# A change to a kernel

A Trainium2 kernel in raw Bass. Each change is traced through the code before it is run; then its result is given, and at the end why.

## The inputs

From the reference program:

~~~python
kernel_name = 'mk_adj_resnorm_d1_adj_r2_7f86a3'
~~~

The reference program's inputs, by name, type and shape:

~~~text
x: float32 [4096, 128]
adj: float32 [4096, 4096]
L0_gnn_gat_W: float32 [3, 128, 128]
L0_gnn_gat_a: float32 [3, 256, 1]
L0_gnn_edge_Wih: float32 [384, 128]
L0_gnn_edge_Whh: float32 [384, 128]
L0_gnn_edge_bih: float32 [384]
L0_gnn_edge_bhh: float32 [384]
L0_gnn_node_Wih: float32 [384, 128]
L0_gnn_node_Whh: float32 [384, 128]
L0_gnn_node_bih: float32 [384]
L0_gnn_node_bhh: float32 [384]
~~~

## The kernel

This version passes the check below. Parts that the changes do not touch are left out, as marked.

~~~python
import itertools
import numpy as np
from contextlib import ExitStack
import concourse.bass as bass
import concourse.mybir as mybir
P = 128
N = 4096
T = N // P
HEADS = 3
G3 = 3 * P
ALPHA = 0.2
NEG_INF = -9.0e15
EPS = 1e-5
KC = 9
SLOTS = 4 * KC
RND = 5
SEG = N // 4
CAND = 32
GT = 4
NG = T // GT
CH = GT * KC
Q = 32
GP = GT * P
ROW = P + 4
# ... lines 25 to 29 left out
ALU = mybir.AluOpType
ACT = mybir.ActivationFunctionType
AX = mybir.AxisListType
def build(nc, d, out):
    ctx = ExitStack()
    with ctx:
        def sb(name, shape, dt=fp32):
            return ctx.enter_context(nc.sbuf_tensor(name, shape, dt))
        def pb(name, shape, dt=fp32):
            return ctx.enter_context(nc.psum_tensor(name, shape, dt))
        def sem(name):
            return ctx.enter_context(nc.semaphore(name))
        e_dram = nc.dram_tensor("e_rows", (2 * HEADS, N), fp32, kind="Internal").ap()
        table = nc.dram_tensor("table", (N + 1, ROW), fp32, kind="Internal").ap()
        TX = sb("TX", [P, T, ROW])
        X = TX[:, :, 0:P]
        ST = sb("ST", [P, N])
        NST = sb("NST", [P, N])
        E6 = sb("E6", [P, T, 2 * HEADS])
        diag = sb("diag", [P, T])
        W = sb("W", [P, HEADS, P])
        WT = sb("WT", [P, HEADS, P])
        a12 = sb("a12", [P, 2 * HEADS])
        U = sb("U", [P, 4 * HEADS])
        Wi = sb("Wi", [P, 2, G3])
        Wh = sb("Wh", [P, 2, G3])
        bT = sb("bT", [P, 4, 3])
        gb = sb("gb", [P, 2, 4])
        ones = sb("ones", [P, P])
# ... lines 59 to 66 left out
        AV = sb("AV", [P, NG, SLOTS])
        MB = sb("MB", [P, NG, 4, SLOTS])
        IDX = sb("IDX", [P, NG, CH])
        TG = sb("TG", [P, NG, CH])
# ... lines 71 to 74 left out
        chk = sb("chk", [P, 6])
        flag = sb("flag", [1, 1], i32)
        V = sb("V", [P, GT, CAND])
        I = sb("I", [P, GT, CAND], u32)
        K = sb("K", [P, GT * CAND])
        K0 = sb("K0", [P, GT * CAND])
        Ks = sb("Ks", [P, GT * CAND], u32)
        KK = sb("KK", [P, 2, GT * CAND], u32)
        QK = sb("QK", [P, 2, 2, 4, CAND])
        S = sb("S", [P, 2, 8 * RND])
        Ku = sb("Ku", [P, 2, SLOTS], u32)
        F = sb("F", [P, 4, SLOTS])
        MH = sb("MH", [P, 4, SLOTS])
        QF = sb("QF", [P, 3, GT, KC])
        HS = sb("HS", [P, 2, P])
        EQ = sb("EQ", [P, HEADS, SLOTS])
        ER = sb("ER", [P, 4 * HEADS, SLOTS])
        sm = sb("sm", [P, 3, 4 * HEADS])
        MN = sb("MN", [P, 4, SLOTS])
        WH = sb("WH", [P, HEADS, SLOTS])
        WQ = [sb(f"WQ{i}", [P, GT, KC, HEADS]) for i in range(2)]
# ... lines 96 to 100 left out
        def tick_cell():
            n = next(cells)
            return tick[:, n:n + 1]
        arena = sb("arena", [P, 7 * N + 256])
        def at(start, size):
            assert start + size <= 7 * N + 256
            return arena[:, start:start + size]
        A = [at(r * N, N) for r in range(4)]
# ... lines 109 to 118 left out
        NS = at(at4, HEADS * GP).rearrange("p (h i) -> p h i", h=HEADS)
        SN = at(at4 + HEADS * GP, GP)
        SC1 = [NST[:, k * GP:(k + 1) * GP] for k in range(6)]
# ... lines 122 to 128 left out
        xg = [sb(f"xg{i}", [P, GP]) for i in range(2)]
        at5 = at4 + (HEADS + 7) * GP
        gs = at(at5, GP)
# ... lines 132 to 135 left out
        GR = pb("GR", [P, 4, GP])
        B = [pb(f"B{i}", [P, 4 * P]) for i in range(4)] + [GR[:, 0, :]]
        s_load = sem("s_load")
        s_c = sem("s_c")
        s_cb = sem("s_cb")
        s_u = sem("s_u")
        s_ue = sem("s_ue")
# ... lines 143 to 146 left out
        fe, fn, gf = ({k: sem(pre + k) for k in ("gates", "tanh", "pre", "n", "new", "chain")} for pre in ("fe_", "fn_", "gf_"))
        y, gy = ({k: sem(pre + k) for k in ("sum", "tr", "y", "sq", "norm", "out0", "out1", "chain")} for pre in ("y_", "gy_"))
        s_wsum, s_sn, s_oh2, s_d2a = map(sem, ("s_wsum", "s_sn", "s_oh2", "s_d2a"))
        a_in = [sem(f"a_in{r}") for r in range(4)]
        h_in = [sem(f"h_in{r}") for r in range(2)]
        h2_in = [sem(f"h2_in{r}") for r in range(2)]
        s_max, s_scan, s_chk, s_sel, s_idx, s_mm, s_hev, s_e, s_score, s_zero, s_tab, s_ok, s_okm, s_flag = map(sem, (
            "s_max", "s_scan", "s_chk", "s_sel", "s_idx", "s_mm", "s_hev", "s_e", "s_score", "s_zero", "s_tab", "s_ok", "s_okm", "s_flag"))
        s_half = sem("s_half")
        x_in = [sem(f"x_in{i}") for i in range(2)]
# ... lines 157 to 163 left out
        LOADS = 16 * 14
        def arrived_x(eng, n, par):
            eng.wait_ge(x_in[par], (n - par) * 8 + 16)
        def arrived(eng, G, par):
            eng.wait_ge(h2_in[par], (G - par) * (8 * CH) + 16 * CH)
        def gates(pe, s, n, k, src, x):
            pe.wait_ge(s["pre"], n + 1)
            for b in range(2):
                nc.tensor.matmul(GR[:, b, :], Wi[:, k, b * P:(b + 1) * P], src, start=True, stop=False)
                nc.tensor.matmul(GR[:, b, :], Wh[:, k, b * P:(b + 1) * P], x, start=False, stop=True)
            nc.tensor.matmul(GR[:, 2, :], Wi[:, k, 2 * P:], src, start=True, stop=True)
            nc.tensor.matmul(GR[:, 3, :], Wh[:, k, 2 * P:], x, start=True, stop=True).then_inc(s["gates"], 1)
        def gates_act(act, s, n, k, sc, for_pool=False):
            act.wait_ge(s["gates"], n + 1)
            act.wait_ge(s["new"], n + 1)
            nc.scalar.activation(sc[0], GR[:, 0, :], ACT.Tanh, scale=0.5, bias=gb[:, k, 0:1])
            last = nc.scalar.activation(sc[1], GR[:, 1, :], ACT.Tanh, scale=0.5, bias=gb[:, k, 1:2])
            if for_pool:
                last.then_inc(s["chain"], 1)
                act.wait_ge(s["chain"], n + 1)
                nc.scalar.activation(sc[1], sc[1], ACT.Identity, scale=0.5, bias=half[:, 0:1])
                nc.scalar.activation(sc[3], GR[:, 2, :], ACT.Identity, bias=gb[:, k, 2:3])
            nc.scalar.activation(sc[2], GR[:, 3, :], ACT.Identity, scale=0.5, bias=gb[:, k, 3:4]).then_inc(s["tanh"], 1)
        def cand_act(act, s, n, k, sc, for_pool=False):
            act.wait_ge(s["pre"], n + 2)
            if for_pool:
                nc.scalar.activation(sc[5], sc[4], ACT.Tanh).then_inc(s["n"], 1)
            else:
                nc.scalar.activation(sc[5], sc[4], ACT.Tanh, bias=gb[:, k, 2:3]).then_inc(s["n"], 1)
        def cand_dve(dve, s, n, sc):
            dve.wait_ge(s["tanh"], n + 1)
            nc.vector.scalar_tensor_tensor(sc[4], sc[0], 1.0, sc[2], ALU.add, ALU.mult).then_inc(s["chain"], 1)
            dve.wait_ge(s["chain"], 3 * n + 1)
            nc.vector.tensor_tensor(sc[4], sc[4], GR[:, 2, :], ALU.add).then_inc(s["pre"], 1)
        def new_dve(dve, s, n, sc, x, dest):
            dve.wait_ge(s["n"], n + 1)
            nc.vector.tensor_tensor(sc[4], x, sc[5], ALU.subtract).then_inc(s["chain"], 1)
            dve.wait_ge(s["chain"], 3 * n + 2)
            nc.vector.scalar_tensor_tensor(sc[4], sc[1], 1.0, sc[4], ALU.add, ALU.mult).then_inc(s["chain"], 1)
            dve.wait_ge(s["chain"], 3 * n + 3)
            nc.vector.scalar_tensor_tensor(dest, sc[4], 0.5, sc[5], ALU.mult, ALU.add).then_inc(s["new"], 1)
        def sum_dve(dve, s, n, G, node, made):
            dve.wait_ge(*made)
            nc.vector.tensor_tensor(gs, node, ST[:, bass.ds(G * GP, GP)], ALU.add).then_inc(s["sum"], 1)
        def back_pe(pe, s, n):
            pe.wait_ge(s["sum"], n + 1)
            pe.wait_ge(s["y"], n + 1)
            for r in range(GT):
                last = nc.tensor.transpose(B[3][:, r * P:(r + 1) * P], gs[:, r * P:(r + 1) * P], ident[:, :])
            last.then_inc(s["tr"], 1)
        def y_dve(dve, s, n, G):
            dve.wait_ge(s["tr"], n + 1)
            dve.wait_ge(s["norm"], n + 1)
            for r in range(GT):
                last = nc.vector.scalar_tensor_tensor(yc[:, r, :], B[3][:, r * P:(r + 1) * P], diag[:, bass.ds(G * GT + r, 1)],
                                                      TX[:, bass.ds(G * GT + r, 1), 0:P].rearrange("p a f -> p (a f)"), ALU.mult, ALU.add)
            last.then_inc(s["chain"], 1)
            dve.wait_ge(s["chain"], 3 * n + 1)
            nc.vector.memset(tick_cell(), 0.0)
            for r in range(GT):
                last = nc.vector.bn_stats(st6[:, r, :], yc[:, r, :])
            last.then_inc(s["chain"], 1)
            dve.wait_ge(s["chain"], 3 * n + 2)
            nc.vector.memset(tick_cell(), 0.0)
            for r in range(GT):
                last = nc.vector.bn_aggr(mv[:, r, :], st6[:, r, :])
            last.then_inc(s["y"], 1)
        def dev_act(act, s, n):
            act.wait_ge(s["y"], n + 2)
            nc.scalar.activation(rstd[:, :], mv[:, :, 1], ACT.Sqrt, bias=eps[:, 0:1]).then_inc(s["sq"], 1)
        def norm_dve(dve, s, n, par, stored):
            dve.wait_ge(s["sq"], n + 1)
            nc.vector.reciprocal(rstd[:, :], rstd[:, :]).then_inc(s["chain"], 1)
            dve.wait_ge(s["chain"], 3 * n + 3)
            dve.wait_ge(s[f"out{par}"], 16 * (stored + 1))
            for r in range(GT):
                last = nc.vector.tensor_scalar(yo[par][:, r, :], yc[:, r, :], mv[:, r, 0:1], rstd[:, r:r + 1], ALU.subtract, ALU.mult)
            last.then_inc(s["norm"], 1)
        def store(sp, s, n, par):
            sp.wait_ge(s["norm"], n + 2)
            sp.dma_start(out.rearrange("(t p) f -> p t f", p=P)[:, bass.ds(n * GT, GT), :], yo[par]).then_inc(s[f"out{par}"], 16)
        def rest(eng, run):
            eng.wait_ge(s_flag, 1)
            with eng.If(eng.value_load(flag[0:1, 0:1], min_val=0, max_val=1) > 0):
                run()
        @block.sync
        def _(sp):
            with nc.allow_non_contiguous_dma(reason="small"):
                sp.dma_start(TX[:, :, 0:P], d["x1"][1:N + 1, :].rearrange("(t p) f -> p t f", p=P)).then_inc(s_load, 16)
                sp.dma_start(iota[:, :], d["iota"]).then_inc(s_load, 16)
                sp.dma_start(W[:, :, :], d["gatW"]).then_inc(s_load, 16)
                sp.dma_start(WT[:, :, :], d["gatWT"]).then_inc(s_load, 16)
                sp.dma_start(a12[:, :], d["a12"]).then_inc(s_load, 16)
                sp.dma_start(diag[:, :], d["diag"]).then_inc(s_load, 16)
                sp.dma_start(Wi[:, :, :], d["Wi"]).then_inc(s_load, 16)
                sp.dma_start(Wh[:, :, :], d["Wh"]).then_inc(s_load, 16)
                sp.dma_start(bT[:, :, :], d["b"]).then_inc(s_load, 16)
                sp.dma_start(ident[:, :], d["ident"]).then_inc(s_load, 16)
                sp.dma_start(rq[:, :], d["rq"]).then_inc(s_load, 16)
                sp.dma_start(bounds[:, :, :], d["bounds"]).then_inc(s_load, 16)
                sp.dma_start(seg1[:, :], d["seg1"]).then_inc(s_load, 16)
                sp.dma_start(dkey[:, :], d["dkey"]).then_inc(s_load, 16)
            def load_adj(G):
                for r in range(GT):
                    t = G * GT + r
                    sp.wait_ge(s_scan, t + 1)
                    sp.wait_ge(s_chk, t + 1)
                    sp.dma_start(A[r], d["adj"][bass.ds(t * P, P), :]).then_inc(a_in[r], 16)
            def load_x(G, par, done):
                sp.wait_ge(done, G + 1)
                sp.dma_start(xg[par][:, :], d["xT"][:, bass.ds(G * GP, GP)]).then_inc(x_in[par], 16)
            load_adj(0)
            with sp.Fori(0, NG // 2 - 1) as it:
                for u in range(2):
                    load_adj(it * 2 + 1 + u)
                    load_x(it * 2 + u, u, fe["new"])
            load_adj(NG - 1)
            load_x(NG - 2, 0, fe["new"])
            load_x(NG - 1, 1, fe["new"])
            sp.wait_ge(s_zero, 1)
            sp.dma_start(table[0:1, :], zrow[0:1, :]).then_inc(s_tab, 16)
            sp.wait_ge(s_score, 1)
            for k in range(4):
                sp.dma_start(table[1 + k * 8 * P:1 + (k + 1) * 8 * P, :].rearrange("(t p) f -> p t f", p=P), TX[:, k * 8:(k + 1) * 8, :]).then_inc(s_tab, 16)
            sp.wait_ge(fe["new"], NG + 2)
            load_x(0, 0, fn["new"])
            load_x(1, 1, fn["new"])
            with sp.Fori(1, NG // 2) as it:
                for u in range(2):
                    load_x(it * 2 + u, u, fn["new"])
                    store(sp, y, it * 2 + u - 2, u)
            store(sp, y, NG - 2, 0)
# ... lines 296 to 298 left out
            def general():
# ... lines 300 to 305 left out
                with nc.allow_non_contiguous_dma(reason="the scores as rows"):
                    for k in range(2 * HEADS):
                        sp.dma_start(e_dram[k, :].rearrange("(t p) -> p t", p=P), E6[:, :, k]).then_inc(g["eg"], 16)
                sp.wait_ge(g["eg"], 16 * 2 * HEADS)
                with sp.Fori(0, T) as t:
                    sp.wait_ge(g["w"], t * HEADS + 1)
                    sp.dma_start(gA[:, :], d["adj"][bass.ds(t * P, P), :]).then_inc(g["a"], 16)
                    for h in range(HEADS):
                        sp.wait_ge(g["att"], t * HEADS + h + 1)
                        sp.dma_start(gEp[:, :], e_dram[h:h + 1, :].to_broadcast([P, N])).then_inc(g["ep"], 16)
                        sp.dma_start(gEm[:, :], e_dram[HEADS + h:HEADS + h + 1, :].to_broadcast([P, N])).then_inc(g["ep"], 16)
                with sp.Fori(0, NG) as G:
                    sp.wait_ge(gf["new"], G * 2 + 1)
                    sp.dma_start(xg[0][:, :], d["xT"][:, bass.ds(G * GP, GP)]).then_inc(gx_in, 16)
                    store(sp, gy, G, 0)
                sp.wait_ge(gy["out0"], 16 * (NG + 1))
            rest(sp, general)
        @block.gpsimd
        def _(pool):
            nc.gpsimd.memset(ones[:, :], 1.0).then_inc(s_c, 1)
            nc.gpsimd.memset(eps[:, :], EPS).then_inc(s_c, 1)
            nc.gpsimd.memset(half[:, :], 0.5).then_inc(s_c, 1)
            pool.sem_inc(fe["pre"], 1)
            pool.sem_inc(fe["new"], 2)
            nc.gpsimd.memset(TX[:, :, P:], 0.0).then_inc(s_c, 1)
            nc.gpsimd.memset(ptick[:, :], 0.0).then_inc(s_carry, 1)
            nc.gpsimd.memset(zrow[:, :], 0.0).then_inc(s_zero, 1)
            pool.wait_ge(s_zero, 1)
            last_row = pool.to_reg(N)
            def carry(n):
                pool.wait_ge(s_carry, n + 1)
                nc.gpsimd.tensor_tensor(ptick[0:1, 1:2], ptick[0:1, 0:1], ptick[0:1, 0:1], ALU.add).then_inc(s_carry, 1)
            def tt(o, a, b, op, s):
                return nc.gpsimd.tensor_tensor(o, a, b, op).then_inc(s, 1)
            def cand_pool(n):
                pool.wait_ge(fe["tanh"], n + 1)
                tt(SC1[4], SC1[0], SC1[2], ALU.mult, s_pool)
                pool.wait_ge(s_pool, n * 4 + 1)
                tt(SC1[4], SC1[4], SC1[2], ALU.add, s_pool)
                pool.wait_ge(s_pool, n * 4 + 2)
                tt(SC1[4], SC1[4], SC1[3], ALU.add, fe["pre"])
            def new_pool(n, par):
                pool.wait_ge(fe["n"], n + 1)
                tt(SC1[4], xg[par][:, :], SC1[5], ALU.subtract, s_pool)
                pool.wait_ge(s_pool, n * 4 + 3)
                tt(SC1[4], SC1[4], SC1[1], ALU.mult, s_pool)
                pool.wait_ge(s_pool, n * 4 + 4)
                tt(ST[:, bass.ds(n * GP, GP)], SC1[4], SC1[5], ALU.add, fe["new"])
            def gather1(G, par, edge):
                pool.wait_ge(s_idx, G + 1)
                for r in range(GT):
                    pool.wait_ge(s_mm, G * GT + r + 7)
                    carry(G * GT + r)
                    for c in range(KC):
                        n = r * KC + c
                        pool.indirect_dma_start(HG1[r % 2][:, c, :], None, d["x1"], bass.IndirectOffsetOnAxis(idx[par][:, n:n + 1], axis=0),
                                                bounds_check=last_row, oob_is_err=False).then_inc(h_in[r % 2], 16)
                    if edge and r == 0:
                        cand_pool(G - 1)
                    if edge and r == 1:
                        new_pool(G - 1, 1 - par)
            gather1(0, 0, False)
            with pool.Fori(0, NG // 2 - 1) as it:
                gather1(it * 2 + 1, 1, True)
                gather1(it * 2 + 2, 0, True)
            gather1(NG - 1, 1, True)
            cand_pool(NG - 1)
            new_pool(NG - 1, 1)
            pool.wait_ge(s_mm, T + 8)
            with pool.Fori(0, NG // 2) as it:
                for par in range(2):
                    G = it * 2 + par
                    pool.wait_ge(s_num, G * GT + 1)
                    pool.wait_ge(s_tab, 16 * 5)
                    nc.gpsimd.tensor_copy(idx[par][:, :], IDX[:, bass.ds(G, 1), :].rearrange("p a c -> p (a c)")).then_inc(s_pidx, 1)
                    pool.wait_ge(s_pidx, G + 1)
                    for r in range(GT):
                        pool.wait_ge(s_num, G * GT + r + 1)
                        carry(G * GT + r + T)
                        for n in range(r * KC, (r + 1) * KC):
# ... lines 386 to 388 left out
        def _(dve):
            dve.sem_inc(g["w"], 1)
            dve.sem_inc(g["att"], 1)
            for s in (y, gy):
                dve.sem_inc(s["y"], 1)
                dve.sem_inc(s["norm"], 1)
            for s in (fn, gf):
                dve.sem_inc(s["pre"], 1)
            dve.sem_inc(fn["new"], 2)
            dve.sem_inc(gf["new"], 1)
            dve.sem_inc(y["out0"], 16)
            dve.sem_inc(y["out1"], 16)
            dve.sem_inc(gy["out0"], 16)
            dve.sem_inc(s_scan, 4)
            dve.sem_inc(g["ed"], 1)
            dve.wait_ge(s_load, LOADS)
            for k in range(2):
                nc.vector.tensor_tensor(gb[:, k, 0:2], bT[:, 2 * k, 0:2], bT[:, 2 * k + 1, 0:2], ALU.add).then_inc(s_cb, 1)
                nc.vector.tensor_copy(gb[:, k, 2:3], bT[:, 2 * k, 2:3]).then_inc(s_cb, 1)
                nc.vector.tensor_scalar(gb[:, k, 3:4], bT[:, 2 * k + 1, 2:3], 0.5, None, ALU.mult).then_inc(s_cb, 1)
            dve.wait_ge(s_cb, 6)
            nc.vector.tensor_scalar(gb[:, :, 0:2], gb[:, :, 0:2], 0.5, None, ALU.mult).then_inc(s_cb, 1)
            dve.wait_ge(s_u, 1)
            for k, o in ((0, 0), (3, 3), (6, 3), (9, 0)):
                last = nc.vector.tensor_copy(U[:, k:k + 3], B[2][:, o:o + 3])
            last.then_inc(s_ue, 1)
            def chain(sem, base):
                count = [0]
                def done(ins, wait=True):
                    ins.then_inc(sem, 1)
                    count[0] += 1
                    if wait:
                        dve.wait_ge(sem, base + count[0])
                return done, count
            def carry():
                nc.vector.memset(tick_cell(), 0.0)
            SEL = 65
            def select(it, par):
                G = it * 2 + par
# ... lines 428 to 438 left out
                KF = KK[:, :, :].bitcast(fp32)
# ... lines 440 to 488 left out
            with dve.Fori(0, NG // 2) as it:
                for par in range(2):
                    for r in range(GT):
                        t = it * 2 * GT + par * GT + r
                        dve.wait_ge(a_in[r], 16 * (it * 2 + par + 1))
                        carry()
                        for s in range(4):
                            last = nc.vector.max(V[:, r, 8 * s:8 * s + 8], A[r][:, s * SEG:(s + 1) * SEG])
                        last.then_inc(s_max, 1)
                        dve.wait_ge(s_max, t + 1)
                        carry()
                        for s in range(4):
                            last = nc.vector.max_index(I[:, r, 8 * s:8 * s + 8], V[:, r, 8 * s:8 * s + 8], A[r][:, s * SEG:(s + 1) * SEG])
                        last.then_inc(s_scan, 1)
                    dve.wait_ge(s_scan, it * 2 * GT + (par + 1) * GT + 4)
                    select(it, par)
            dve.wait_ge(s_chk, T + 4)
            done, count = chain(s_ok, 0)
            done(nc.vector.tensor_reduce(chk[:, 0:1], MB[:, :, :, :].rearrange("p a b s -> p (a b s)"), AX.X, ALU.add), False)
            done(nc.vector.tensor_scalar(E6[:, :, 0], diag[:, :], 0.0, None, ALU.is_gt))
            done(nc.vector.tensor_tensor(E6[:, :, 1], sgn[:, :, 0], E6[:, :, 0], ALU.subtract))
            done(nc.vector.tensor_reduce(chk[:, 1:2], E6[:, :, 1], AX.X, ALU.add), False)
            done(nc.vector.tensor_reduce(chk[:, 3:4], sgn[:, :, 1], AX.X, ALU.add))
            nc.vector.tensor_tensor(chk[:, 2:3], chk[:, 1:2], chk[:, 0:1], ALU.subtract).then_inc(s_okm, 1)
            dve.wait_ge(s_okm, 2)
            done(nc.vector.tensor_scalar(chk[0:1, 4:5], B[3][0:1, 0:1], 0.0, None, ALU.not_equal))
            nc.vector.scalar_tensor_tensor(flag[0:1, 0:1], B[3][0:1, 1:2], 0.0, chk[0:1, 4:5], ALU.not_equal, ALU.max).then_inc(s_flag, 1)
            dve.wait_ge(s_e, T)
            EB = B[2][:, 0:T * HEADS].rearrange("p (t h) -> p t h", h=HEADS)
            done(nc.vector.tensor_scalar(E6[:, :, 0:HEADS], EB, ALPHA, None, ALU.mult))
            nc.vector.tensor_tensor(TX[:, :, P:P + HEADS], E6[:, :, 0:HEADS], EB, ALU.max).then_inc(s_score, 1)
            dve.wait_ge(s_score, 1)
            SOFT, SOFTA = 43, 21
            def scores(G, par):
                done, count = chain(s_soft, G * SOFT)
                arrived(dve, G, par)
                H = HG2[par].rearrange("p (t k) f -> p t k f", k=KC)
                B4 = lambda x: x[:, :, :].rearrange("p (b h) s -> p b h s", h=HEADS)
                for q in range(4):
                    for t in range(GT):
                        o = EQ[Q * t:Q * (t + 1), :, :].rearrange("p h (k q) -> p k h q", q=4)[:, :, :, q]
                        done(nc.vector.tensor_copy(o, H[Q * q:Q * (q + 1), t, :, P:P + HEADS]), q == 3 and t == GT - 1)
                mb = MB[:, bass.ds(G, 1), :, :].rearrange("p a b s -> p (a b) s")
                each_head = lambda x: x.unsqueeze(2).to_broadcast([P, 4, HEADS, SLOTS])
                each_row = lambda x: x.unsqueeze(1).to_broadcast([P, 4, HEADS, SLOTS])
                done(nc.vector.tensor_scalar(MN[:, :, :], mb, 1.0, -NEG_INF, ALU.subtract, ALU.mult), False)
                done(nc.vector.tensor_tensor(B4(ER), each_row(EQ[:, :, :]), each_head(mb), ALU.mult))
                done(nc.vector.tensor_tensor(B4(ER), B4(ER), each_head(MN[:, :, :]), ALU.add))
                done(nc.vector.tensor_reduce(sm[:, 0, :], ER[:, :, :], AX.X, ALU.max))
                nc.vector.tensor_tensor(ER[:, :, :], ER[:, :, :], sm[:, 0, :].unsqueeze(2).to_broadcast([P, 4 * HEADS, SLOTS]), ALU.subtract).then_inc(s_ex, 1)
                done(nc.vector.tensor_copy(tgt2[par][:, :], TG[:, bass.ds(G, 1), :].rearrange("p a c -> p (a c)")), False)
                assert count[0] == SOFTA, count[0]
# ... lines 541 to 558 left out
            def spread(t, r, par):
                dve.wait_ge(s_num, t + 7)
                of = tgt2[par][:, r * KC:(r + 1) * KC].unsqueeze(2).to_broadcast([P, KC, P])
                nc.vector.tensor_tensor(OH2[r % 2], iota[:, :].unsqueeze(1).to_broadcast([P, KC, P]), of, ALU.is_equal).then_inc(s_oh2, 1)
                dve.wait_ge(s_oh2, t + 1)
                nc.vector.tensor_tensor(D2[r % 2][:, :, 0, :], OH2[r % 2], WQ[par][:, r, :, 0:1].to_broadcast([P, KC, P]), ALU.mult).then_inc(s_d2, 1)
            def node_sum(m, par):
                new_dve(dve, fn, m, SC2, xg[par][:, :], gs)
                sum_dve(dve, y, m, m, gs, (fn["new"], m + 3))
            def step(G, par, node, ahead, stored=0):
                spread(G * GT, 0, par)
                if node:
                    cand_dve(dve, fn, G - 2, SC2)
                spread(G * GT + 1, 1, par)
                if node:
                    node_sum(G - 2, par)
                spread(G * GT + 2, 2, par)
                if ahead:
                    scores(G + 1, 1 - par)
                spread(G * GT + 3, 3, par)
                if node:
                    y_dve(dve, y, G - 2, G - 2)
                if ahead:
                    softmax(G + 1, 1 - par)
                if node:
                    norm_dve(dve, y, G - 2, par, stored)
            dve.wait_ge(fe["new"], NG + 2)
            scores(0, 0)
            softmax(0, 0)
# ... lines 588 to 600 left out
            def general():
# ... lines 602 to 604 left out
                with dve.Fori(0, T) as t:
                    dve.wait_ge(g["at"], 16 * (t + 1))
                    blk = gA[:, bass.ds(t * P, P)]
                    nc.vector.tensor_tensor(blk, blk, off, ALU.mult).then_inc(g["off"], 1)
                    dve.wait_ge(g["off"], t + 1)
                    nc.vector.tensor_scalar(gB[:, :], gA[:, :], 0.0, None, ALU.is_gt)
                    nc.vector.tensor_scalar(gC[:, :], gA[:, :], 0.0, None, ALU.is_lt).then_inc(g["pm"], 1)
                    dve.wait_ge(g["e"], t + 1)
                    nc.vector.tensor_scalar(gH2[:, :], B[4][:, 0:6], ALPHA, None, ALU.mult).then_inc(g["off2"], 1)
                    dve.wait_ge(g["off2"], t + 1)
                    nc.vector.tensor_tensor(E6[:, bass.ds(t, 1), :].rearrange("p a f -> p (a f)"), B[4][:, 0:6], gH2[:, :], ALU.max).then_inc(g["ed"], 1)
                with dve.Fori(0, T) as t:
                    dve.wait_ge(g["a"], 16 * (t + 1))
                    blk = gA[:, bass.ds(t * P, P)]
                    nc.vector.tensor_tensor(blk, blk, off, ALU.mult).then_inc(g["aoff"], 1)
                    dve.wait_ge(g["aoff"], t + 1)
                    for h in range(HEADS):
                        i = t * HEADS + h
                        c = [0]
                        def link(ins):
                            ins.then_inc(g["chain"], 1)
                            c[0] += 1
                            dve.wait_ge(g["chain"], i * 5 + c[0])
# ... lines 628 to 630 left out
                        link(nc.vector.scalar_tensor_tensor(gC[:, :], gA[:, :], 0.0, gEm[:, :], ALU.is_lt, ALU.mult))
                        nc.vector.tensor_tensor(gB[:, :], gB[:, :], gC[:, :], ALU.add).then_inc(g["att"], 1)
                        dve.wait_ge(g["att"], i + 2)
                        link(nc.vector.tensor_scalar(gC[:, :], gA[:, :], 0.0, NEG_INF, ALU.is_equal, ALU.mult))
                        link(nc.vector.tensor_tensor(gB[:, :], gB[:, :], gC[:, :], ALU.add))
                        nc.vector.tensor_reduce(gmx[:, 1:2], gB[:, :], AX.X, ALU.max, negate=True).then_inc(g["mx"], 1)
                        dve.wait_ge(g["ex"], i + 1)
                        link(nc.vector.reciprocal(gmx[:, 3:4], gmx[:, 2:3]))
                        nc.vector.scalar_tensor_tensor(gB[:, :], gB[:, :], gmx[:, 3:4], gA[:, :], ALU.mult, ALU.mult).then_inc(g["w"], 1)
                with dve.Fori(0, NG) as G:
                    cand_dve(dve, gf, G * 2, SC2)
                    dve.wait_ge(gx_in, 16 * (G + 1))
                    new_dve(dve, gf, G * 2, SC2, xg[0][:, :], ST[:, bass.ds(G * GP, GP)])
                    cand_dve(dve, gf, G * 2 + 1, SC2)
                    new_dve(dve, gf, G * 2 + 1, SC2, xg[0][:, :], gs)
                    sum_dve(dve, gy, G, G, gs, (gf["new"], G * 2 + 3))
                    y_dve(dve, gy, G, G)
                    norm_dve(dve, gy, G, 0, G)
            rest(dve, general)
        @block.scalar
        def _(act):
            act.sem_inc(g["ev"], 1)
# ... lines 653 to 658 left out
            def count_signs(t, r):
                act.wait_ge(s_chk, t + 4)
                nc.scalar.activation(junk, A[r], ACT.Sign, accum_out=sgn[:, bass.ds(t, 1), 0:1].rearrange("p a b -> p (a b)")).then_inc(s_half, 1)
                act.wait_ge(s_half, t + 1)
                nc.scalar.activation(junk, A[r], ACT.Relu, scale=-1.0, accum_out=sgn[:, bass.ds(t, 1), 1:2].rearrange("p a b -> p (a b)")).then_inc(s_chk, 1)
            def weigh(G, par):
                for r in range(GT):
                    act.wait_ge(s_oh, G * GT + r + 1)
                    for c in range(KC):
                        last = nc.scalar.activation(D1[r][:, c, 0, :], D1[r][:, c, 1, :], ACT.Copy, scale=vQ[par][:, r * KC + c:r * KC + c + 1])
                    last.then_inc(s_d1, 1)
            def evict(t, r):
                act.wait_ge(s_mm, t + 9)
                nc.scalar.activation(ST[:, bass.ds(t * P, P)], B[r % 2][:, 0:P], ACT.Copy)
                nc.scalar.activation(HS[:, r % 2, :], B[r % 2][:, P:2 * P], ACT.Copy).then_inc(s_hev, 1)
            def step1(G, par, edge, ahead):
                weigh(G, par)
                if edge:
                    gates_act(act, fe, G - 1, 0, SC1, True)
                for r in range(GT):
                    t = G * GT + r
                    if ahead:
                        act.wait_ge(a_in[r], 16 * (G + 2))
                        count_signs(t + GT, r)
                    evict(t, r)
                    if edge and r == 0:
                        cand_act(act, fe, G - 1, 0, SC1, True)
            for r in range(GT):
                act.wait_ge(a_in[r], 16)
                count_signs(r, r)
            act.wait_ge(s_c, 4)
            act.wait_ge(s_cb, 7)
            step1(0, 0, False, True)
            with act.Fori(0, NG // 2 - 1) as it:
                step1(it * 2 + 1, 1, True, True)
                step1(it * 2 + 2, 0, True, True)
            step1(NG - 1, 1, True, False)
            gates_act(act, fe, NG - 1, 0, SC1, True)
            cand_act(act, fe, NG - 1, 0, SC1, True)
            def spread(t, r, par):
                act.wait_ge(s_oh2, t + 1)
                for c in range(KC):
                    for h in range(1, HEADS):
                        last = nc.scalar.activation(D2[r % 2][:, c, h, :], OH2[r % 2][:, c, :], ACT.Copy, scale=WQ[par][:, r, c, h:h + 1])
                last.then_inc(s_d2a, 1)
            def evict2(t, r):
                act.wait_ge(s_num, t + 9)
                nc.scalar.activation(NS[:, :, r * P:(r + 1) * P], B[r % 2][:, 0:G3].rearrange("p (h i) -> p h i", h=HEADS), ACT.Copy).then_inc(s_ns, 1)
            def mean_heads(G):
                act.wait_ge(s_wsum, G + 1)
                nc.scalar.activation(SN, B[2][:, :], ACT.Copy, scale=1.0 / HEADS).then_inc(s_sn, 1)
            def exp(G):
                act.wait_ge(s_ex, 2 * G + 1)
                nc.scalar.activation(ER[:, :, :], ER[:, :, :], ACT.Exp).then_inc(s_ex, 1)
# ... lines 713 to 750 left out
            def general():
                with act.Fori(0, T) as t:
                    act.wait_ge(g["mm"], t + 2)
                    nc.scalar.activation(ST[:, bass.ds(t * P, P)], B[0][:, 0:P], ACT.Copy)
                    nc.scalar.activation(gH[:, :], B[0][:, P:G3], ACT.Copy).then_inc(g["ev"], 1)
                with act.Fori(0, T) as t:
                    for h in range(HEADS):
# ... lines 758 to 760 left out
                        for q in range(8):
                            act.wait_ge(g["tr"], 8 * i + q + 2)
                            nc.scalar.activation(gW[:, q * 512:(q + 1) * 512], B[q % 2][:, :], ACT.Copy).then_inc(g["cp"], 1)
                        act.wait_ge(g["num"], i + 1)
                        nc.scalar.activation(gN[:, h, :], B[2][:, 0:P], ACT.Copy).then_inc(g["nev"], 1)
                    act.wait_ge(g["sup"], t + 1)
                    nc.scalar.activation(NST[:, bass.ds(t * P, P)], B[3][:, 0:P], ACT.Copy, scale=1.0 / HEADS).then_inc(g["sev"], 1)
                with act.Fori(0, NG) as G:
                    for k in range(2):
# ... lines 770 to 774 left out
        def _(pe):
# ... lines 776 to 778 left out
            pe.sem_inc(g["tr"], 1)
            pe.wait_ge(s_load, LOADS)
            pe.wait_ge(s_c, 4)
            for h in range(HEADS):
                for k in range(2):
                    last = nc.tensor.matmul(B[2][:, 3 * k + h:3 * k + h + 1], WT[:, h, :], a12[:, 3 * k + h:3 * k + h + 1], start=True, stop=True)
            last.then_inc(s_u, 1)
            pe.wait_ge(s_ue, 1)
            def edge_gates(G, par):
                pe.wait_ge(s_hev, G * GT + GT + 2)
                arrived_x(pe, G, par)
                gates(pe, fe, G, 0, ST[:, bass.ds(G * GP, GP)], xg[par][:, :])
            def sums(G, par, edge):
                if edge:
                    edge_gates(G - 1, 1 - par)
                for r in range(GT):
                    t = G * GT + r
                    pe.wait_ge(h_in[r % 2], 16 * KC * (G * 2 + r // 2 + 1))
                    pe.wait_ge(s_d1, t + 1)
                    pe.wait_ge(s_hev, t + 1)
                    for c in range(KC):
                        last = nc.tensor.matmul(B[r % 2][:, 0:2 * P], HG1[r % 2][:, c, :], D1[r][:, c, :, :].rearrange("p w i -> p (w i)"), start=(c == 0), stop=(c == KC - 1))
                    last.then_inc(s_mm, 1)
                    pe.wait_ge(s_hev, t + 3)
                    nc.tensor.matmul(B[2][:, bass.ds(t * HEADS, HEADS)], HS[:, r % 2, :], U[:, 0:HEADS], start=True, stop=True).then_inc(s_e, 1)
            sums(0, 0, False)
            with pe.Fori(0, NG // 2 - 1) as it:
                sums(it * 2 + 1, 1, True)
                sums(it * 2 + 2, 0, True)
            sums(NG - 1, 1, True)
            edge_gates(NG - 1, 1)
            pe.wait_ge(s_okm, 1)
            nc.tensor.matmul(B[3][0:1, 0:2], ones[:, 0:1], chk[:, 2:4], start=True, stop=True).then_inc(s_okm, 1)
            def heads(t, r, rows):
                pe.wait_ge(s_d2, t + 1)
                pe.wait_ge(s_d2a, t + 1)
                pe.wait_ge(s_ns, t + 1)
                for c in range(KC):
                    last = nc.tensor.matmul(B[r % 2][:, 0:G3], rows(r, c), D2[r % 2][:, c, :, :].rearrange("p h i -> p (h i)"), start=(c == 0), stop=(c == KC - 1))
                last.then_inc(s_num, 1)
            def times_w(G):
                pe.wait_ge(s_ns, G * GT + GT + 2)
                for h in range(HEADS):
                    last = nc.tensor.matmul(B[2][:, :], W[:, h, :], NS[:, h, :], start=(h == 0), stop=(h == HEADS - 1))
                last.then_inc(s_wsum, 1)
            def node_gates(G, par):
                pe.wait_ge(s_sn, G + 1)
                arrived_x(pe, G + NG, par)
                gates(pe, fn, G, 1, SN, xg[par][:, :])
            def step(G, par, before, node):
                rows = lambda r, c: HG2[par][:, r * KC + c, 0:P]
                t = G * GT
                heads(t, 0, rows)
                if before:
                    times_w(G - 1)
                heads(t + 1, 1, rows)
                if node:
                    back_pe(pe, y, G - 2)
                if before:
                    node_gates(G - 1, 1 - par)
                heads(t + 2, 2, rows)
                heads(t + 3, 3, rows)
            pe.wait_ge(s_score, 1)
            pe.wait_ge(fe["pre"], NG + 1)
            step(0, 0, False, False)
            step(1, 1, True, False)
            with pe.Fori(1, NG // 2) as it:
                step(it * 2, 0, True, True)
                step(it * 2 + 1, 1, True, True)
            times_w(NG - 1)
            back_pe(pe, y, NG - 2)
            node_gates(NG - 1, 1)
            back_pe(pe, y, NG - 1)
            def general():
                pe.wait_ge(g["ld"], 16)
                with pe.Fori(0, T) as t:
# ... lines 855 to 862 left out
                    nc.tensor.matmul(B[4][:, 0:6], gH[:, 0:P], U[:, 0:6], start=True, stop=False)
                    nc.tensor.matmul(B[4][:, 0:6], gH[:, P:], U[:, 6:12], start=False, stop=True).then_inc(g["e"], 1)
                with pe.Fori(0, T) as t:
                    for h in range(HEADS):
# ... lines 867 to 893 left out
def kernel(x, adj, L0_gnn_gat_W, L0_gnn_gat_a, L0_gnn_edge_Wih, L0_gnn_edge_Whh, L0_gnn_edge_bih, L0_gnn_edge_bhh,
# ... lines 895 to 898 left out
    x, adj = np.asarray(x), np.asarray(adj)
# ... lines 900 to 902 left out
    arrays = {
# ... lines 904 to 910 left out
        "iota": np.tile(np.arange(P, dtype=np.float32), (P, 1)),
        "rq": quad % Q,
        "bounds": np.tile(np.stack([np.arange(4), np.arange(1, 5)]).astype(np.float32) * N, (P, 1, 1)),
        "seg1": np.tile(np.repeat(np.arange(4, dtype=np.float32) * SEG + 1, 8), (P, GT)) + quad // Q * N,
# ... lines 915 to 917 left out
    d = {k: nc.dram_tensor("in_" + k, v.shape, mybir.dt.from_np(v.dtype), kind="ExternalInput").ap() for k, v in arrays.items()}
    out = nc.dram_tensor("out", (N, P), fp32, kind="ExternalOutput").ap()
# ... lines 920 to 923 left out
~~~

## The check

Each version is built for the chip and then run in the instruction-level simulator with its race detector on. The run must end, and the outputs must be finite and agree with the reference within bounds. A version can fail by a data race, a semaphore race, a deadlock, NaN or inf, wrong values, a read of memory that it has not written, or a refusal by the build. The simulator fills memory that was never written with NaN and refuses most reads of bytes that still belong to an earlier tile.

## Change 1, to the kernel above

~~~diff
--- before.py
+++ after.py
@@ -248,6 +248,16 @@
                 run()
         @block.sync
         def _(sp):
+            def load_adj(G):
+                for r in range(GT):
+                    t = G * GT + r
+                    sp.wait_ge(s_scan, t + 1)
+                    sp.wait_ge(s_chk, t + 1)
+                    sp.dma_start(A[r], d["adj"][bass.ds(t * P, P), :]).then_inc(a_in[r], 16)
+            def load_x(G, par, done):
+                sp.wait_ge(done, G + 1)
+                sp.dma_start(xg[par][:, :], d["xT"][:, bass.ds(G * GP, GP)]).then_inc(x_in[par], 16)
+            load_adj(0)
             with nc.allow_non_contiguous_dma(reason="small"):
                 sp.dma_start(TX[:, :, 0:P], d["x1"][1:N + 1, :].rearrange("(t p) f -> p t f", p=P)).then_inc(s_load, 16)
                 sp.dma_start(iota[:, :], d["iota"]).then_inc(s_load, 16)
@@ -263,16 +273,6 @@
                 sp.dma_start(bounds[:, :, :], d["bounds"]).then_inc(s_load, 16)
                 sp.dma_start(seg1[:, :], d["seg1"]).then_inc(s_load, 16)
                 sp.dma_start(dkey[:, :], d["dkey"]).then_inc(s_load, 16)
-            def load_adj(G):
-                for r in range(GT):
-                    t = G * GT + r
-                    sp.wait_ge(s_scan, t + 1)
-                    sp.wait_ge(s_chk, t + 1)
-                    sp.dma_start(A[r], d["adj"][bass.ds(t * P, P), :]).then_inc(a_in[r], 16)
-            def load_x(G, par, done):
-                sp.wait_ge(done, G + 1)
-                sp.dma_start(xg[par][:, :], d["xT"][:, bass.ds(G * GP, GP)]).then_inc(x_in[par], 16)
-            load_adj(0)
             with sp.Fori(0, NG // 2 - 1) as it:
                 for u in range(2):
                     load_adj(it * 2 + 1 + u)
@@ -282,9 +282,10 @@
             load_x(NG - 1, 1, fe["new"])
             sp.wait_ge(s_zero, 1)
             sp.dma_start(table[0:1, :], zrow[0:1, :]).then_inc(s_tab, 16)
-            sp.wait_ge(s_score, 1)
             for k in range(4):
-                sp.dma_start(table[1 + k * 8 * P:1 + (k + 1) * 8 * P, :].rearrange("(t p) f -> p t f", p=P), TX[:, k * 8:(k + 1) * 8, :]).then_inc(s_tab, 16)
+                part = (slice(0, 10), slice(10, 20), slice(20, T - GT), slice(T - GT, T))[k]
+                sp.wait_ge(s_score, 1 if k < 3 else 2)
+                sp.dma_start(table[1 + part.start * P:1 + part.stop * P, :].rearrange("(t p) f -> p t f", p=P), TX[:, part, :]).then_inc(s_tab, 16)
             sp.wait_ge(fe["new"], NG + 2)
             load_x(0, 0, fn["new"])
             load_x(1, 1, fn["new"])
@@ -332,6 +333,13 @@
             nc.gpsimd.memset(zrow[:, :], 0.0).then_inc(s_zero, 1)
             pool.wait_ge(s_zero, 1)
             last_row = pool.to_reg(N)
+            pool.wait_ge(s_load, LOADS)
+            for k in range(2):
+                nc.gpsimd.tensor_tensor(gb[:, k, 0:2], bT[:, 2 * k, 0:2], bT[:, 2 * k + 1, 0:2], ALU.add).then_inc(s_cb, 1)
+                nc.gpsimd.tensor_copy(gb[:, k, 2:3], bT[:, 2 * k, 2:3]).then_inc(s_cb, 1)
+                nc.gpsimd.tensor_scalar(gb[:, k, 3:4], bT[:, 2 * k + 1, 2:3], 0.5, None, ALU.mult).then_inc(s_cb, 1)
+            pool.wait_ge(s_cb, 6)
+            nc.gpsimd.tensor_scalar(gb[:, :, 0:2], gb[:, :, 0:2], 0.5, None, ALU.mult).then_inc(s_cb, 1)
             def carry(n):
                 pool.wait_ge(s_carry, n + 1)
                 nc.gpsimd.tensor_tensor(ptick[0:1, 1:2], ptick[0:1, 0:1], ptick[0:1, 0:1], ALU.add).then_inc(s_carry, 1)
@@ -360,17 +368,15 @@
                         n = r * KC + c
                         pool.indirect_dma_start(HG1[r % 2][:, c, :], None, d["x1"], bass.IndirectOffsetOnAxis(idx[par][:, n:n + 1], axis=0),
                                                 bounds_check=last_row, oob_is_err=False).then_inc(h_in[r % 2], 16)
-                    if edge and r == 0:
+                    if edge and r == 1:
                         cand_pool(G - 1)
-                    if edge and r == 1:
+                    if edge and r == 2:
                         new_pool(G - 1, 1 - par)
             gather1(0, 0, False)
             with pool.Fori(0, NG // 2 - 1) as it:
                 gather1(it * 2 + 1, 1, True)
                 gather1(it * 2 + 2, 0, True)
-            gather1(NG - 1, 1, True)
-            cand_pool(NG - 1)
-            new_pool(NG - 1, 1)
+            gather1(NG - 1, 1, False)
             pool.wait_ge(s_mm, T + 8)
             with pool.Fori(0, NG // 2) as it:
                 for par in range(2):
@@ -401,17 +407,6 @@
             dve.sem_inc(gy["out0"], 16)
             dve.sem_inc(s_scan, 4)
             dve.sem_inc(g["ed"], 1)
-            dve.wait_ge(s_load, LOADS)
-            for k in range(2):
-                nc.vector.tensor_tensor(gb[:, k, 0:2], bT[:, 2 * k, 0:2], bT[:, 2 * k + 1, 0:2], ALU.add).then_inc(s_cb, 1)
-                nc.vector.tensor_copy(gb[:, k, 2:3], bT[:, 2 * k, 2:3]).then_inc(s_cb, 1)
-                nc.vector.tensor_scalar(gb[:, k, 3:4], bT[:, 2 * k + 1, 2:3], 0.5, None, ALU.mult).then_inc(s_cb, 1)
-            dve.wait_ge(s_cb, 6)
-            nc.vector.tensor_scalar(gb[:, :, 0:2], gb[:, :, 0:2], 0.5, None, ALU.mult).then_inc(s_cb, 1)
-            dve.wait_ge(s_u, 1)
-            for k, o in ((0, 0), (3, 3), (6, 3), (9, 0)):
-                last = nc.vector.tensor_copy(U[:, k:k + 3], B[2][:, o:o + 3])
-            last.then_inc(s_ue, 1)
             def chain(sem, base):
                 count = [0]
                 def done(ins, wait=True):
@@ -501,6 +496,7 @@
                             last = nc.vector.max_index(I[:, r, 8 * s:8 * s + 8], V[:, r, 8 * s:8 * s + 8], A[r][:, s * SEG:(s + 1) * SEG])
                         last.then_inc(s_scan, 1)
                     dve.wait_ge(s_scan, it * 2 * GT + (par + 1) * GT + 4)
+                    dve.wait_ge(s_load, LOADS)
                     select(it, par)
             dve.wait_ge(s_chk, T + 4)
             done, count = chain(s_ok, 0)
@@ -510,14 +506,23 @@
             done(nc.vector.tensor_reduce(chk[:, 1:2], E6[:, :, 1], AX.X, ALU.add), False)
             done(nc.vector.tensor_reduce(chk[:, 3:4], sgn[:, :, 1], AX.X, ALU.add))
             nc.vector.tensor_tensor(chk[:, 2:3], chk[:, 1:2], chk[:, 0:1], ALU.subtract).then_inc(s_okm, 1)
+            for a, b, bank in ((0, T - GT, B[2]), (T - GT, T, B[3])):
+                EB = bank[:, 0:T * HEADS].rearrange("p (t h) -> p t h", h=HEADS)
+                dve.wait_ge(s_e, b)
+                done(nc.vector.tensor_scalar(E6[:, a:b, 0:HEADS], EB[:, a:b, :], ALPHA, None, ALU.mult))
+                nc.vector.tensor_tensor(TX[:, a:b, P:P + HEADS], E6[:, a:b, 0:HEADS], EB[:, a:b, :], ALU.max).then_inc(s_score, 1)
+            dve.wait_ge(s_score, 2)
             dve.wait_ge(s_okm, 2)
-            done(nc.vector.tensor_scalar(chk[0:1, 4:5], B[3][0:1, 0:1], 0.0, None, ALU.not_equal))
-            nc.vector.scalar_tensor_tensor(flag[0:1, 0:1], B[3][0:1, 1:2], 0.0, chk[0:1, 4:5], ALU.not_equal, ALU.max).then_inc(s_flag, 1)
-            dve.wait_ge(s_e, T)
-            EB = B[2][:, 0:T * HEADS].rearrange("p (t h) -> p t h", h=HEADS)
-            done(nc.vector.tensor_scalar(E6[:, :, 0:HEADS], EB, ALPHA, None, ALU.mult))
-            nc.vector.tensor_tensor(TX[:, :, P:P + HEADS], E6[:, :, 0:HEADS], EB, ALU.max).then_inc(s_score, 1)
-            dve.wait_ge(s_score, 1)
+            done(nc.vector.tensor_scalar(chk[0:1, 4:5], B[3][0:1, P:P + 1], 0.0, None, ALU.not_equal))
+            nc.vector.scalar_tensor_tensor(flag[0:1, 0:1], B[3][0:1, P + 1:P + 2], 0.0, chk[0:1, 4:5], ALU.not_equal, ALU.max).then_inc(s_flag, 1)
+            for n in (NG - 2, NG - 1):
+                dve.wait_ge(fe["tanh"], n + 1)
+                done(nc.vector.scalar_tensor_tensor(SC1[4], SC1[0], 1.0, SC1[2], ALU.add, ALU.mult))
+                nc.vector.tensor_tensor(SC1[4], SC1[4], SC1[3], ALU.add).then_inc(fe["pre"], 1)
+                dve.wait_ge(fe["n"], n + 1)
+                done(nc.vector.tensor_tensor(SC1[4], xg[n % 2][:, :], SC1[5], ALU.subtract))
+                done(nc.vector.tensor_tensor(SC1[4], SC1[4], SC1[1], ALU.mult))
+                nc.vector.tensor_tensor(ST[:, n * GP:(n + 1) * GP], SC1[4], SC1[5], ALU.add).then_inc(fe["new"], 1)
             SOFT, SOFTA = 43, 21
             def scores(G, par):
                 done, count = chain(s_soft, G * SOFT)
@@ -686,15 +691,20 @@
             for r in range(GT):
                 act.wait_ge(a_in[r], 16)
                 count_signs(r, r)
+            act.wait_ge(s_u, 1)
+            for k, o in ((0, 0), (3, 3), (6, 3), (9, 0)):
+                last = nc.scalar.activation(U[:, k:k + 3], B[2][:, o:o + 3], ACT.Copy)
+            last.then_inc(s_ue, 1)
             act.wait_ge(s_c, 4)
             act.wait_ge(s_cb, 7)
             step1(0, 0, False, True)
             with act.Fori(0, NG // 2 - 1) as it:
                 step1(it * 2 + 1, 1, True, True)
                 step1(it * 2 + 2, 0, True, True)
-            step1(NG - 1, 1, True, False)
-            gates_act(act, fe, NG - 1, 0, SC1, True)
-            cand_act(act, fe, NG - 1, 0, SC1, True)
+            step1(NG - 1, 1, False, False)
+            for n in (NG - 2, NG - 1):
+                gates_act(act, fe, n, 0, SC1, True)
+                cand_act(act, fe, n, 0, SC1, True)
             def spread(t, r, par):
                 act.wait_ge(s_oh2, t + 1)
                 for c in range(KC):
@@ -788,7 +798,7 @@
                 pe.wait_ge(s_hev, G * GT + GT + 2)
                 arrived_x(pe, G, par)
                 gates(pe, fe, G, 0, ST[:, bass.ds(G * GP, GP)], xg[par][:, :])
-            def sums(G, par, edge):
+            def sums(G, par, edge, scores=B[2]):
                 if edge:
                     edge_gates(G - 1, 1 - par)
                 for r in range(GT):
@@ -800,15 +810,15 @@
                         last = nc.tensor.matmul(B[r % 2][:, 0:2 * P], HG1[r % 2][:, c, :], D1[r][:, c, :, :].rearrange("p w i -> p (w i)"), start=(c == 0), stop=(c == KC - 1))
                     last.then_inc(s_mm, 1)
                     pe.wait_ge(s_hev, t + 3)
-                    nc.tensor.matmul(B[2][:, bass.ds(t * HEADS, HEADS)], HS[:, r % 2, :], U[:, 0:HEADS], start=True, stop=True).then_inc(s_e, 1)
+                    nc.tensor.matmul(scores[:, bass.ds(t * HEADS, HEADS)], HS[:, r % 2, :], U[:, 0:HEADS], start=True, stop=True).then_inc(s_e, 1)
             sums(0, 0, False)
             with pe.Fori(0, NG // 2 - 1) as it:
                 sums(it * 2 + 1, 1, True)
                 sums(it * 2 + 2, 0, True)
-            sums(NG - 1, 1, True)
-            edge_gates(NG - 1, 1)
+            sums(NG - 1, 1, False, B[3])
             pe.wait_ge(s_okm, 1)
-            nc.tensor.matmul(B[3][0:1, 0:2], ones[:, 0:1], chk[:, 2:4], start=True, stop=True).then_inc(s_okm, 1)
+            pe.wait_ge(s_score, 2)
+            nc.tensor.matmul(B[3][0:1, P:P + 2], ones[:, 0:1], chk[:, 2:4], start=True, stop=True).then_inc(s_okm, 1)
             def heads(t, r, rows):
                 pe.wait_ge(s_d2, t + 1)
                 pe.wait_ge(s_d2a, t + 1)
@@ -838,9 +848,11 @@
                     node_gates(G - 1, 1 - par)
                 heads(t + 2, 2, rows)
                 heads(t + 3, 3, rows)
-            pe.wait_ge(s_score, 1)
+            edge_gates(NG - 2, 0)
+            edge_gates(NG - 1, 1)
+            pe.wait_ge(s_flag, 1)
+            step(0, 0, False, False)
             pe.wait_ge(fe["pre"], NG + 1)
-            step(0, 0, False, False)
             step(1, 1, True, False)
             with pe.Fori(1, NG // 2) as it:
                 step(it * 2, 0, True, True)
~~~

### Trace

1. Hunks in order (T = 32, NG = 8, GT = 4, GP = 512).
- H1/H2: `load_adj(0)` moves ahead of the 14 `s_load` DMAs on SP (`A[0..3]`, `a_in`, `s_scan`, `s_chk`).
- H3: table stores split 0:10, 10:20, 20:28, 28:32; waits `s_score` 1,1,1,2.
- H4: `gb` setup moves to GpSimd (`s_load`, `s_cb`).
- H5: `cand_pool` moves to r==1, `new_pool` to r==2; groups 6 and 7 leave GpSimd.
- H6: DVE loses its `s_load` wait, the `gb` setup and the `U` copies.
- H7: DVE waits `s_load` before each `select`.
- H8: scores in two parts, `B[2]` tiles 0:28, `B[3]` tiles 28:32; flag reads `B[3][0:1, P:P+2]`; DVE runs the edge chain for n = 6, 7 on `SC1`, `xg`, `ST`.
- H9: ACT copies `U` from `B[2]`; `step1(7)` has no edge; `gates_act`/`cand_act` for 6, 7 follow.
- H10/H11: PE writes group 7 scores to `B[3]`; check matmul at columns 128:130 after `s_score` 2.
- H12: PE runs `edge_gates(6)`, `edge_gates(7)`, waits `s_flag`, then `step(0)`.

2. H1/H2. `load_adj(0)` waits `s_scan` and `s_chk` ≥ 1..4. `dve.sem_inc(s_scan, 4)` comes before any DVE wait. The `s_chk` seed is in left-out ACT lines; `act.wait_ge(s_chk, t + 4)` at t = 0 and `dve.wait_ge(s_chk, T + 4)` both imply a seed of 4. Do the moved loads break `LOADS`? No: they increment `a_in`, and `s_load` still totals 224. The DVE `max` scans read only `A[r]`, behind `a_in[r]`.

3. H4/H6/H7. GpSimd reads `bT` after `s_load`; all operands are SBUF. The six ops write disjoint columns of `gb`, and the in-place halving is behind `s_cb` ≥ 6. ACT reads `gb` after `s_cb` ≥ 7. The waits removed from DVE are `s_load`, `s_cb`, `s_u`. `s_load` returns before `select`, whose body is partly left out. DVE printed code reads no `gb`.

4. H9, `U`. ACT waits `s_u` ≥ 1, reads `B[2][:, 0:6]`, last copy increments `s_ue`. PE waits `s_ue` before its first score write to `B[2]`. The Trainium skill, "PSUM — Partial Sum Buffer", gives ScalarE a strict FIFO queue. ACT reading PSUM into fp32 SBUF is legal. Closed by `pe.wait_ge(s_ue, 1)`.

5. H5, deadlock? In `gather1(G)`, `cand_pool(G-1)` needs `fe["tanh"]` ≥ G. ACT gives it in `step1(G)` after `weigh`, needing `edge_gates(G-1)`, which opens `sums(G)`. Gathers r=0,1 wait `s_mm` ≥ 4G+7, 4G+8. From `evict`'s `t + 9` the seed is 8, so tiles up to 4G−1 are needed, all before `sums(G)`. `cand_act` follows `evict(t, 0)` and waits `pre` ≥ G+1, which `cand_pool` gives after gather r=1; nothing there needs the later `evict(t+1)`. Gather r=2 waits 4G+9, tile 4G done: independent of `pre`. `new_pool` then finds `n`. The `s_pool` counts run n = 0..5 in order. No cycle.

6. `xg` on SP. `load_x(6)` waits `new` ≥ 7 = 2 + five increments, `new_pool(4)`. `load_x(7)` waits 8, `new_pool(5)` in `gather1(6)`. Both arrive. DVE reads `xg[n%2]` behind `fe["n"]`, which follows `edge_gates(n)` and its `arrived_x`. The reload waits `new` ≥ 10, reached after DVE n = 7 (8→9→10).

7. Scores part 1. DVE waits `s_e` ≥ 28, reads `B[2]` columns 0:84. Does PE still write that bank? Tiles 28..31 go to `B[3]` columns 84:96. The next `B[2]` write is `times_w(0)`, after `s_score` ≥ 2. `E6` earlier reads: `chk[:, 1:2]` reduce is covered by the next waited `done`, since both count on `s_ok`. `TX` columns 128:131 were memset by GpSimd; PE's `s_c` ≥ 4 then `s_e` orders that.

8. Scores part 2. DVE waits `s_e` ≥ 32, reads `B[3]` columns 84:96, all written by `start=True` matmuls; the clear touches bits, not data. The check matmul waits `s_score` ≥ 2; DVE reads columns 128:130 after `s_okm` ≥ 2. `back_pe` writes `B[3]` after `s_flag`. The part-2 `tensor_scalar` touches `E6[:, 28:32]`, disjoint from part 1.

9. H3. Stores 0..2 read `TX` tiles 0:28 after `s_score` 1; DVE part 2 writes tiles 28:32, disjoint bytes. Rows: 1..1281, ..2561, ..3585, ..4097. `s_tab` totals 16·5 = 80, equal to GpSimd's wait. SP's waits rise 1,1,1,2 on increments from one engine.

10. Edge chain n = 6. PE `edge_gates(6)`: `s_hev` ≥ 30, `x_in[0]` ≥ 64, `pre` ≥ 7 (1 + six, `cand_pool(5)`). ACT `gates_act(6)`: `gates` 7, `new` 7. It writes `SC1[0..3]`. Are readers of round 5 done? `cand_pool(5)` read 0, 2, 3: ordered through `pre` 7 and `gates` 7. `new_pool(5)` reads `SC1[1]` and `SC1[5]` and raises `new` to 8. `gates_act(n)` waits only `new` ≥ n+1 = 7, which is `new_pool(4)`. So does something else order the write of `SC1[1]` after `new_pool(5)`'s read?

11. Before the change `new_pool(G-1)` sat at r==1, ahead of gather r=2 in GpSimd's stream; now it sits after gather r=2 and ahead of gather r=3. General case: `gates_act(G)` needs `edge_gates(G)`, after `sums(G)` has consumed gather r=3 of group G through `h_in[1]`. `gather1(G)` holds `new_pool(G-1)`. Its `SC1[1]` read increments `s_pool`, and `pool.wait_ge(s_pool, n * 4 + 4)` completes it before gather r=3 issues. Closed for `SC1[1]`. The last op, reading `SC1[4]`, `SC1[5]`, is followed by `carry`; ACT next writes `SC1[5]` in `cand_act(G)` after `pre`. For n = 6 that `pre` now comes from DVE, which also writes `SC1[4]` after only `tanh` ≥ 7. Is `new_pool(5)`'s last op seen complete? SP's `load_x(7)` waits `new` 8, but `edge_gates(6)` waits `x_in[0]` only. SP issues the table stores later, and GpSimd alone waits them. The remaining link is GpSimd's own order: `carry` waits `s_carry` on a later GpSimd instruction in `gather1(7)`, before gathers that PE consumes ahead of `s_e` 32. That later completion follows the earlier op in queue order.

12. Edge chain n = 7. PE `edge_gates(7)` waits `pre` ≥ 8, from DVE n = 6 after `tanh` 7, so `GR` is free. ACT `gates_act(7)` waits `gates` 8 and `new` ≥ 8. `new` was already 8 from `new_pool(5)`. ACT order: `cand_act(6)` writes `SC1[5]`, increments `n` to 7, then `gates_act(7)` writes `SC1[1]` with Tanh. DVE, after `n` ≥ 7, runs subtract, then `tensor_tensor(SC1[4], SC1[4], SC1[1], ALU.mult)`, reading round 6's `SC1[1]`. What orders this read before ACT's write? `new` 9 would, but the wait is 8. `gates` 8 descends from `pre` 8, issued before the read. In the old code `edge_gates(7)` followed all of `sums(7)`, hence gathers behind `new_pool(6)`; that link is removed. No line orders the two: a write-after-read race on `NST[:, 512:1024]`, ACT against DVE, unordered on every schedule.

13. Remaining. The order PE check matmul → flag → DVE n = 6 needs `edge_gates(6)`, which follows the check matmul: no cycle. `step(0)` needs DVE `spread`, after n = 7, whose gates precede it on PE. `pre` reaches 9 for `NG + 1`.

14. Weighing. The build sees no new memory and no illegal operand. Counts all close, so no hang. The certain fault is step 12, the unordered `SC1[1]` write in `gates_act(7)` against DVE's multiply for n = 6. The race detector should stop the run with a data race before values are compared.

Verdict before the run: it fails with a data race (chance of passing: 5 in 100).

### Result

The version failed with a data race.

~~~text
RaceCondition: Single-core race (core 0)
WRITE(NST) without proper synchronization with prior op READ(NST) which is DVE instruction #1048, but this WRITE is only synchronized with DVE instructions through #1046.
Prior Instruction I-1423 : DVE TensorTensor wait:S[s_ok]>=10 out=[dt.float32@NST_set+2048:[[4096, 128], [1, 512]]] in=[dt.float32@NST_set+2048:[[4096, 128], [1, 512]], dt.float32@NST_set+512:[[4096, 128], [1, 512]]] op=AluOpType.mult  update:S[s_ok]++1
Current Instruction I-3247 : ACT Activation out=[dt.float32@NST_set+512:[[4096, 128], [1, 512]]] in=[dt.float32@GR_set+512:[[2048, 128], [1, 512]], dt.float32@gb_set+1:[[8, 128], [1, 1]], 0.5, 0] func=ActivationFunctionType.Tanh  update:S[fe_chain]++1
~~~

## Trying a fix

Step 12 found this fault. WRITE I-3247 is the Tanh into `SC1[1]` (`NST`+512) of `gates_act` for n = 7; READ I-1423, DVE #1048, is the n = 6 multiply by it. ACT is ordered only through #1046, the add that raises `fe["pre"]` to 8.

~~~diff
--- before.py
+++ after.py
@@ -704,4 +704,5 @@
             step1(NG - 1, 1, False, False)
             for n in (NG - 2, NG - 1):
+                act.wait_ge(fe["new"], n + 2)
                 gates_act(act, fe, n, 0, SC1, True)
                 cand_act(act, fe, n, 0, SC1, True)
~~~

The wait asks for 9 at n = 7, raised by DVE's last op of round 6, after the multiply. At n = 6 it asks for 8, from `new_pool(5)`, before DVE writes `SC1[4]`. Neither needs later ACT work: `cand_act(6)` precedes the wait for 9, so no cycle appears. The remaining risk is a later race in the second phase, hidden by this stop or resting on left-out aliases. Chance of passing: 86 in 100.

The patched version passed the check.

The pass bears out that round 7's Tanh lacked the wait for round 6 on DVE, and the patch adds no deadlock in the simulator; it was not run on a chip. It does not show whether the wait for 8 at n = 6 was needed too, since both waits were added together. It cures the fault. It gives up the overlap of ACT's gate Tanhs with the end of the preceding round. Elsewhere `gates_act` still asks `n + 1` of `fe["new"]` and `fn["new"]`, both seeded 2, so those calls still rest on indirect chains. The calls with `fn` stand in left-out lines, so their chains cannot be traced here.

## Why change 1 failed

The deciding rule, from the Trainium skill ("Trainium Architecture — The Big Picture"), is that engines are ordered only through semaphores, so an overwrite on another engine must be ordered after the earlier read, by a direct wait or by a chain of waits. Before the change `edge_gates(NG - 1, 1)` followed `sums(NG - 1, 1, True)`, whose later gathers were issued after `new_pool(6)` had waited for its multiply. On a chip, if ACT's writes overtake the read, `ST[:, 3072:3584]` can be built in whole or in part from round 7's gate, or from its Tanh before the 0.5 scale and bias.

The trace in hindsight. Step 12 decided it. Step 5's "independent of `pre`" is false: tile 4G follows `edge_gates(G - 1)`, which waits `pre` ≥ G. `cand_pool(G - 2)` already meets that, so the no-cycle finding stands. The `s_chk` and `s_mm` seeds in steps 2 and 5 stand in left-out lines and were inferred from printed waits, and step 3 left `select` partly unseen. In the patched version ACT waits `new` ≥ 8, `new_pool(5)`'s last op, before `gates_act(6)`, and `tanh` 7 releases DVE only after that.

To carry over. When a pipeline stage moves to another engine or its rounds are placed back to back, recount each buffer-reuse wait against its semaphore's seed. A wait one round short may have been covered only by an indirect chain that the move removes.
